# A change to a kernel

A Trainium2 kernel in Tile. Each change is traced through the code before it is run; then its result is given, and at the end why.

## The inputs

From the reference program:

~~~python
kernel_name = 'mk_gnn_resnorm_d2_gnn_r8_920a73'
~~~

The reference program's inputs, by name, type and shape:

~~~text
x: float32 [6250, 160]
src: int32 [200000]
dst: int32 [200000]
edge_attr_10: float32 [200000, 10]
edge_attr_4: float32 [200000, 4]
node_vec1: float32 [6250, 1]
L0_gnn_W1: float32 [64, 64]
L0_gnn_W2: float32 [32, 64]
L0_gnn_W3: float32 [64, 32]
L0_gnn_W4: float32 [32, 32]
L0_gnn_W5: float32 [32, 32]
L0_gnn_Ws: float32 [64, 64]
L0_gnn_Wv: float32 [32, 32]
L1_gnn_W_si0: float32 [64, 64]
L1_gnn_W_si1: float32 [32, 32]
L1_gnn_W_l1_0: float32 [64, 64]
L1_gnn_W_l1_1: float32 [32, 32]
L1_gnn_W_l2_00: float32 [64, 64]
L1_gnn_W_l2_10: float32 [32, 64]
L1_gnn_W_l2_01: float32 [64, 32]
L1_gnn_W_l2_11: float32 [32, 32]
L1_gnn_W_fc1: float32 [10, 100]
L1_gnn_W_fc2: float32 [100, 192]
~~~

## The kernel

This version passes the check below. Parts that the changes do not touch are left out, as marked.

~~~python
import math
from contextlib import ExitStack
import concourse.bass as bass
import concourse.tile as tile
from concourse import bass_isa, mybir
from concourse.bass import ds
from concourse.masks import make_identity
from concourse._compat import with_exitstack
F32 = mybir.dt.float32
BF16 = mybir.dt.bfloat16
I32 = mybir.dt.int32
AF = mybir.ActivationFunctionType
ALU = mybir.AluOpType
AX = mybir.AxisListType
PSUM = bass.MemoryType.PSUM
P = 128
N = 6250
E = 200000
D = 160
M0, M1 = 64, 32
J = 4
CH = P * J
NCH = -(-E // CH)
NB = -(-N // P)
EPS = 1e-5
UNROLL = 4
# ... lines 27 to 30 left out
LIN_S = 1.0 / math.sqrt(M0)
LIN_V = 1.0 / math.sqrt(M1)
FC_SCALE = math.sqrt(2.0) / math.sqrt(10.0) / math.sqrt(100.0)
L2_SCALE = 0.5 / math.sqrt(M0 + M1) / math.sqrt(16.0)
W = 40
NW = N + W + 2
GRING = 8
def closing(b):
    f = math.sqrt(min(1.0, P * (b + 1) / N))
    return min(NCH - 1, math.ceil((E * f + 5.0 * math.sqrt(E * f * (1.0 - f))) / CH) - 1)
@with_exitstack
def gnn_kernel(ctx: ExitStack, tc: tile.TileContext, x, src, dst, ea, sh, avec,
               w1t, w2t, w3t, w4t, w5t, ws, wv, wsi0, wsi1, wl10, wl11,
               w00, w10, w01, w11, wfc1, wfc2, out):
    nc = tc.nc
    weights = (w1t, w2t, w3t, w4t, w5t, ws, wv, wsi0, wsi1, wl10, wl11, w00, w10, w01, w11, wfc1, wfc2)
    keep = ctx.enter_context(tc.tile_pool(name="keep", bufs=1))
    rel = keep.tile([P, NCH, J], F32, name="rel")
    srcs = keep.tile([P, NCH, J], I32, name="srcs")
    low = keep.tile([1, NCH + 1], I32, name="low")
    fits = keep.tile([1, 1], I32, name="fits")
    with tc.tile_pool(name="ends", bufs=1) as ep:
        dsts = ep.tile([P, NCH, J], I32, name="dsts")
        closed = ep.tile([1, NCH], F32, name="closed")
        nc.vector.memset(closed, 0.0)
        for b in range(NB):
            if closing(b) < NCH - 1:
                nc.vector.memset(closed[:, closing(b) + 1:], float(P * (b + 1)))
        nc.sync.dma_start(dsts, dst)
        nc.scalar.dma_start(srcs, src)
        nc.vector.tensor_copy(rel, dsts)
        mm = ep.tile([P, 2, NCH], F32, name="mm")
# ... lines 63 to 65 left out
        mx = ep.tile([P, 2, NCH], F32, name="mx")
        nc.gpsimd.partition_all_reduce(mx.rearrange("p a c -> p (a c)"), mm.rearrange("p a c -> p (a c)"),
                                       P, bass_isa.ReduceOp.max)
        nc.vector.tensor_tensor(rel, rel, mx[:, 1, :, None].to_broadcast([P, NCH, J]), op=ALU.add)
        nc.vector.memset(low, 0)
        lowf = ep.tile([1, NCH], F32, name="lowf")
        nc.vector.tensor_scalar(lowf, mx[0:1, 1, :], -1.0, 0.0, op0=ALU.mult, op1=ALU.max)
        nc.vector.tensor_scalar(low[:, 0:NCH], lowf, float(N), None, op0=ALU.min)
        far = ep.tile([1, 4], F32, name="far")
        span = ep.tile([1, NCH], F32, name="span")
# ... lines 76 to 80 left out
        lim = ep.tile([1, 4], F32, name="lim")
# ... lines 82 to 87 left out
    with tc.If(go > 0) as both:
        windowed(tc, x, srcs, rel, low, ea, sh, avec, *weights, out)
    with both.Else():
        general(tc, x, srcs, dst, ea, sh, avec, *weights, out)
@with_exitstack
def windowed(ctx: ExitStack, tc: tile.TileContext, x, srcs, rel, low, ea, sh, avec,
             w1t, w2t, w3t, w4t, w5t, ws, wv, wsi0, wsi1, wl10, wl11,
             w00, w10, w01, w11, wfc1, wfc2, out):
    nc = tc.nc
    const = ctx.enter_context(tc.tile_pool(name="const", bufs=1))
    dram = ctx.enter_context(tc.tile_pool(name="dram", bufs=1, space=bass.MemoryType.DRAM))
    ytab = dram.tile([N, D], F32, name="ytab")
    btab = dram.tile([N, D], F32, name="btab")
    accA = const.tile([P, 4, NW], F32, name="accA")
    accB = const.tile([P, NW], F32, name="accB")
    ident = const.tile([P, P], F32, name="ident")
    iota = const.tile([P, W], F32, name="iota")
    nc.gpsimd.iota(iota, pattern=[[1, W]], base=0, channel_multiplier=0,
                   allow_small_or_imprecise_dtypes=True)
    make_identity(nc, ident)
    eps = const.tile([P, 1], F32, name="eps")
    nc.vector.memset(eps, EPS)
    a_sb = const.tile([P, NB], F32, name="a_sb")
    nc.sync.dma_start(a_sb, avec)
    wb = const.tile([P, 5, D], F32, name="wb")
    wn = const.tile([P, 2 * D], F32, name="wn")
    wn2 = const.tile([M1, 2 * D], F32, name="wn2")
    wc = const.tile([P, 5, D], F32, name="wc")
    fc1 = const.tile([P, 100], F32, name="fc1")
    fc2 = const.tile([100, 192], F32, name="fc2")
    def clear():
        for k in range(4):
            nc.vector.memset(accA[:, k, :], 0.0)
        nc.vector.memset(accB, 0.0)
    def sums(layer, table, gp, hp, sp):
        with ExitStack() as s:
            wp = s.enter_context(tc.tile_pool(name=f"w{layer}", bufs=2))
            np_ = s.enter_context(tc.tile_pool(name=f"n{layer}", bufs=2))
            po = s.enter_context(tc.tile_pool(name=f"po{layer}", bufs=1, space=PSUM))
            if not layer:
                pn = s.enter_context(tc.tile_pool(name="pn", bufs=1, space=PSUM))
            pa = s.enter_context(tc.tile_pool(name=f"pa{layer}", bufs=2 if layer else 4, space=PSUM))
            if layer:
                xp = s.enter_context(tc.tile_pool(name="xp", bufs=2))
                ph_ = s.enter_context(tc.tile_pool(name="ph", bufs=1, space=PSUM))
                pp = s.enter_context(tc.tile_pool(name="pp", bufs=2, space=PSUM))
            s.enter_context(tc.manual_schedule())
            G, S, SH, ET, H, M, PA, AT, RAW = {}, {}, {}, {}, {}, {}, {}, {}, {}
            def load(c):
                g = G[c] = gp.tile([P, J, D], F32, name="g")
                for j in range(J):
                    nc.gpsimd.indirect_dma_start(
                        out=g[:, j, :], out_offset=None, in_=table,
                        in_offset=bass.IndirectOffsetOnAxis(ap=srcs[:, c, j:j + 1], axis=0))
                if c % 4 == 0 and layer:
                    n = min(4, NCH - c)
                    et = ET[c // 4] = xp.tile([P, 4, CH // 2], F32, name="et")
                    part = ea[:, c * CH:(c + n) * CH].rearrange("f (c h e) -> f c h e", c=n, h=2)
                    for r in range(2):
                        nc.sync.dma_start(et[64 * r:64 * r + 10, :n, :], part[:, :, r, :])
                if c == 0:
                    attributes(0)
                if c % 32 == 12:
                    attributes(c // 32 + 1)
            def attributes(b):
                n = min(32, NCH - 32 * b)
                if n <= 0:
                    return
                raw = RAW[b] = hp.tile([P, 512], F32, name="raw", bufs=1)
                if n < 32:
                    nc.vector.memset(raw, 0.0)
                for q in range(4):
                    nc.sync.dma_start(raw[32 * q:32 * q + n, :],
                                      sh[32 * b:32 * b + n, 32 * q:32 * q + 32, :].rearrange("c p f -> c (p f)"))
            def turn(b):
                if b in RAW:
                    SH[b] = hp.tile([P, 16, 32], F32, name="sh")
                    nc.vector.transpose(SH[b], RAW.pop(b).rearrange("r (p f) -> r f p", f=16))
            def onehot(c):
                if c == 0:
                    turn(0)
                if c % 32 == 20:
                    turn(c // 32 + 1)
                oh = po.tile([P, J, W], F32, name="oh")
                nc.vector.tensor_tensor(oh, iota[:, None, :].to_broadcast([P, J, W]),
                                        rel[:, c, :, None].to_broadcast([P, J, W]), op=ALU.is_equal)
                S[c] = sp.tile([P, J, 4, W], F32, name="S")
                attr = SH[c // 32][:, :, c % 32].rearrange("p (j k) -> p j k", j=J)
                nc.vector.tensor_tensor(S[c], oh[:, :, None, :].to_broadcast([P, J, 4, W]),
                                        attr[:, :, :, None].to_broadcast([P, J, 4, W]), op=ALU.mult)
            def hidden(c):
                ph = ph_.tile([100, 2, CH], F32, name="ph")
                for r in range(2):
                    nc.tensor.matmul(ph[:, r, 0:CH // 2], fc1[64 * r:64 * r + 10, :],
                                     ET[c // 4][64 * r:64 * r + 10, c % 4, :], start=True, stop=True)
                H[c] = wp.tile([100, J, P], F32, name="h")
                nc.scalar.activation(H[c].rearrange("f j (r p) -> f j r p", r=2),
                                     ph[:, :, 0:CH // 2].rearrange("f r (p j) -> f j r p", j=J),
                                     AF.Relu, scale=FC_SCALE)
            def message(c):
                m = M[c] = wp.tile([P, J, 320], F32, name="m")
                h = H.pop(c)
                for q in range(0, J, 2):
                    pw = pp.tile([P, 2, 192], F32, name="pw")
                    for j in range(2):
                        nc.tensor.matmul(pw[:, j, :], h[:, q + j, :], fc2, start=True, stop=True)
                    y = G[c][:, q:q + 2, :]
                    thirds = m[:, q:q + 2, 0:288].rearrange("p j (d u) -> p j d u", d=3)
                    nc.vector.tensor_tensor(
                        thirds[:, :, 0:2, 32:96], pw[:, :, 0:128].rearrange("p j (a u) -> p j a u", a=2),
                        y[:, :, None, 0:64].to_broadcast([P, 2, 2, 64]), op=ALU.mult)
                    y1 = y[:, :, 64:160].rearrange("p j (d u) -> p j d u", d=3)
                    nc.vector.tensor_tensor(
                        thirds[:, :, :, 0:32], y1,
                        pw[:, :, None, 128:160].to_broadcast([P, 2, 3, 32]), op=ALU.mult)
                    nc.vector.tensor_tensor(
                        m[:, q:q + 2, 224:320].rearrange("p j (d u) -> p j d u", d=3), y1,
                        pw[:, :, None, 160:192].to_broadcast([P, 2, 3, 32]), op=ALU.mult)
            def repeat(c):
                M[c] = wp.tile([P, J, P], F32, name="r", bufs=3)
                nc.scalar.activation(M[c].rearrange("p j (k f) -> p j k f", k=4),
                                     G[c][:, :, None, 128:160].to_broadcast([P, J, 4, 32]), AF.Copy)
            def matmuls(c):
                one = S.pop(c)
                if layer:
                    t = M.pop(c)
                    ab = PA[c] = pa.tile([P, 7, W], F32, name="ab")
                    parts = [(ab[:, 4, :], slice(0, 128), slice(0, 1)),
                             (ab[:, 0:4, :], slice(128, 256), slice(0, 4)),
                             (ab[0:64, 5:7, :], slice(256, 320), slice(2, 4))]
                    for o, f, k in parts:
                        for j in range(J):
                            nc.tensor.matmul(o, t[:, j, f], one[:, j, k, :], start=(j == 0), stop=(j == J - 1),
                                             skip_group_check=True)
                else:
                    t, r = G[c], M.pop(c)
                    ab = PA[c] = pa.tile([P, 8, W], F32, name="ab")
                    for j in range(J):
                        nc.tensor.matmul(ab[:, 0:4, :], t[:, j, 0:128], one[:, j, :, :],
                                         start=(j == 0), stop=(j == J - 1), skip_group_check=True)
                    for j in range(J):
                        nc.tensor.matmul(ab[:, 4:8, :], r[:, j, :], one[:, j, :, :], start=(j == 0), stop=(j == J - 1), skip_group_check=True)
                del G[c]
            def add(c):
                if c % 8 == 0:
                    n = min(8, NCH - c)
                    _, AT[c // 8] = nc.values_load_multi_w_load_instructions(
                        low[0:1, c:c + n], engines=[mybir.EngineType.DVE], min_val=0, max_val=N,
                        skip_runtime_bounds_check_because="clamped on chip")
                at = AT[c // 8][c % 8]
                ab = PA.pop(c)
                def into(rows, k, part):
                    v = accA[rows, k, ds(at, W)] if k is not None else accB[rows, ds(at, W)]
                    nc.vector.tensor_tensor(v, v, part, op=ALU.add)
                if layer:
                    into(slice(0, 128), None, ab[:, 4, :])
                    into(slice(0, 64), slice(1, 4), ab[0:64, 1:4, :])
                    into(slice(64, 128), slice(0, 2), ab[64:128, 0:2, :])
                    for i in range(2):
                        into(slice(32 * i, 32 * i + 32), 0, ab[32 * i:32 * i + 32, 5 + i, :])
                else:
                    into(slice(0, 128), slice(0, 4), ab[:, 0:4, :])
                    for k in range(4):
                        into(slice(32 * k, 32 * k + 32), None, ab[32 * k:32 * k + 32, 4 + k, :])
            T = {}
            def rows(b):
                return min(P, N - b * P)
            def projected(name, pool, weights, b):
                r = rows(b)
                po = T[name, b] = pool.tile([P, D], F32, name=name)
                for g in range(5):
                    lhs = accA[:, g, b * P:b * P + r] if g < 4 else accB[:, b * P:b * P + r]
                    nc.tensor.matmul(po[:r], lhs, weights[:, g, :], start=(g == 0), stop=(g == 4))
            def deviation(b):
                r = rows(b)
                sd = T["sd", b] = np_.tile([P, 1], F32, name="sd")
                nc.scalar.activation(sd[:r], T["mv", b][:r, 1:2], AF.Sqrt, bias=eps[:r])
            def moments(b, z):
                r = rows(b)
                stats = np_.tile([P, 6], F32, name="stats")
                nc.vector.bn_stats(stats[:r], z[:r])
                mv = T["mv", b] = np_.tile([P, 2], F32, name="mv")
                nc.vector.bn_aggr(mv[:r], stats[:r])
            def normed(name, b):
                r = rows(b)
                rs = np_.tile([P, 1], F32, name="rs")
                nc.vector.reciprocal(rs[:r], T.pop(("sd", b))[:r])
                o = T[name, b] = np_.tile([P, D], F32, name=name)
                nc.vector.tensor_scalar(o[:r], T.pop(("z", b))[:r], T.pop(("mv", b))[:r, 0:1], rs[:r],
                                        op0=ALU.subtract, op1=ALU.mult)
            def fetch(b):
                xt = T["xt", b] = np_.tile([P, D], F32, name="xt")
                nc.sync.dma_start(xt[:rows(b)], x[b * P:b * P + rows(b), :])
            def project(b):
                projected("ph", pn, wb, b)
            def rectify(b):
                r = rows(b)
                rl = T["rl", b] = np_.tile([P, D], F32, name="rl")
                nc.scalar.activation(rl[:r], T.pop(("ph", b))[:r], AF.Relu)
                for k in range(4):
                    nc.vector.memset(accA[:, k, b * P:b * P + r], 0.0)
                nc.vector.memset(accB[:, b * P:b * P + r], 0.0)
            def residual(b):
                r = rows(b)
                z = T["z", b] = np_.tile([P, D], F32, name="z")
                nc.vector.scalar_tensor_tensor(z[:r], T.pop(("xt", b))[:r], 2.0, T.pop(("rl", b))[:r],
                                               op0=ALU.mult, op1=ALU.add)
                moments(b, z)
            def turned(b):
                r = rows(b)
                x1 = T["x1", b]
                xp = T["xp", b] = pn.tile([P, 2, P], F32, name="xp")
                nc.tensor.transpose(xp[:, 0, :r], x1[:r, 0:P], ident[:r, :r])
                nc.tensor.transpose(xp[:M1, 1, :r], x1[:r, P:D], ident[:r, :r])
            def kept(b):
                r = rows(b)
                xp = T.pop(("xp", b))
                xT = T["xT", b] = np_.tile([P, 2, P], F32, name="xT")
                nc.scalar.activation(xT[:, 0, :r], xp[:, 0, :r], AF.Copy)
                nc.scalar.activation(xT[:M1, 1, :r], xp[:M1, 1, :r], AF.Copy)
            def linear(b):
                r = rows(b)
                xT = T.pop(("xT", b))
                pl = T["pl", b] = pn.tile([P, 2 * D], F32, name="pl")
                nc.tensor.matmul(pl[:r], xT[:, 0, :r], wn, start=True, stop=False)
                nc.tensor.matmul(pl[:r], xT[:M1, 1, :r], wn2, start=False, stop=True)
            def written(b):
                r = rows(b)
                pl = T.pop(("pl", b))
                y = np_.tile([P, D], F32, name="y")
                nc.scalar.activation(y[:r], pl[:r, 0:D], AF.Copy, scale=a_sb[:r, b:b + 1])
                nc.scalar.dma_start(ytab[b * P:b * P + r, :], y[:r])
                base = np_.tile([P, D], F32, name="base")
                nc.vector.scalar_tensor_tensor(base[:r], pl[:r, D:2 * D], a_sb[:r, b:b + 1], T.pop(("x1", b))[:r],
                                               op0=ALU.mult, op1=ALU.add)
                nc.sync.dma_start(btab[b * P:b * P + r, :], base[:r])
            def fetch_base(b):
                base = T["base", b] = np_.tile([P, D], F32, name="base")
                nc.sync.dma_start(base[:rows(b)], btab[b * P:b * P + rows(b), :])
            def project_last(b):
                r = rows(b)
                po = T["po", b] = pp.tile([P, 2, 192], F32, name="pw").rearrange("p j u -> p (j u)")
                for g in range(5):
                    lhs = accA[:, g, b * P:b * P + r] if g < 4 else accB[:, b * P:b * P + r]
                    nc.tensor.matmul(po[:r, 0:D], lhs, wc[:, g, :], start=(g == 0), stop=(g == 4))
            def residual_last(b):
                r = rows(b)
                z = T["z", b] = np_.tile([P, D], F32, name="z")
                nc.vector.scalar_tensor_tensor(z[:r], T.pop(("po", b))[:r, 0:D], a_sb[:r, b:b + 1],
                                               T.pop(("base", b))[:r], op0=ALU.mult, op1=ALU.add)
                moments(b, z)
            def sent(b):
                normed("o", b)
                nc.sync.dma_start(out[b * P:b * P + rows(b), :], T.pop(("o", b))[:rows(b)])
            if layer:
                stages = [(load, 0), (onehot, 1), (hidden, 1), (message, 2), (matmuls, 3), (add, 4)]
                parts = [(fetch_base, 3), (project_last, 5), (residual_last, 6), (deviation, 7), (sent, 8)]
            else:
                stages = [(load, 0), (onehot, 1), (repeat, 1), (matmuls, 2), (add, 5)]
                parts = [(fetch, 4), (project, 6), (rectify, 7), (residual, 8), (deviation, 9),
                         (lambda b: normed("x1", b), 10), (turned, 11), (kept, 12), (linear, 13), (written, 14)]
            for t in range(NCH + 15):
                for f, lag in stages:
                    if 0 <= t - lag < NCH:
                        f(t - lag)
                for f, lag in parts:
                    for b in range(NB):
                        if closing(b) == t - lag:
                            f(b)
    with tc.tile_pool(name="wp", bufs=1) as wp, tc.tile_pool(name="wpp", bufs=2, space=PSUM) as wpp:
        for w in (wb, wn, wn2, wc):
            nc.vector.memset(w, 0.0)
        for r in range(2):
            nc.scalar.dma_start(fc1[64 * r:64 * r + 10, :], wfc1)
        nc.scalar.dma_start(fc2, wfc2)
        wss = wp.tile([M0, M0], F32, name="wss")
        nc.sync.dma_start(wss, ws)
        wvs = wp.tile([M1, M1], F32, name="wvs")
        nc.sync.dma_start(wvs, wv)
        def product(name, wt, right, scale):
            k, m = wt.shape
            n = right.shape[1]
            ts = wp.tile([k, m], F32, name=name + "_t")
            nc.sync.dma_start(ts, wt)
            pp = wpp.tile([m, n], F32, name="pp")
            nc.tensor.matmul(pp, ts, right, start=True, stop=True)
            r = wp.tile([m, n], F32, name=name + "_s")
            nc.scalar.activation(r, pp, AF.Copy, scale=scale)
            return r
        p1 = product("p1", w1t, wss, C0 * LIN_S)
# ... lines 378 to 380 left out
        p5 = product("p5", w5t, wvs, C1 * INV6 * LIN_V)
        def put(k, block, half, w, vec, sign=1.0):
            g, r = (k, block) if block < 4 else (4, k)
            cols = slice(0, M0) if vec is None else slice(M0 + M1 * vec, M0 + M1 * (vec + 1))
            nc.vector.tensor_scalar(wb[32 * r:32 * r + 32, g, cols], w[32 * half:32 * half + 32, :],
                                    sign, None, op0=ALU.mult)
        for half in range(2):
            put(0, half, half, p1, None)
            for i in range(3):
                put(i + 1, half, half, p3, i)
        for i in range(3):
            put(0, 2 + i, 0, p4, i)
# ... lines 393 to 395 left out
        for o, (w_0, w_1) in enumerate(((wl10, wl11), (wsi0, wsi1))):
            nc.sync.dma_start(wn[0:M0, o * D:o * D + M0], w_0)
            for i in range(2):
                nc.sync.dma_start(wn[M0 + M1 * i:M0 + M1 * (i + 1),
                                     o * D + M0 + M1 * i:o * D + M0 + M1 * (i + 1)], w_1)
            nc.sync.dma_start(wn2[:, o * D + 128:o * D + 160], w_1)
        nc.vector.tensor_scalar(wn[0:M0, :], wn[0:M0, :], LIN_S, None, op0=ALU.mult)
        nc.vector.tensor_scalar(wn[M0:P, :], wn[M0:P, :], LIN_V, None, op0=ALU.mult)
        nc.vector.tensor_scalar(wn2, wn2, LIN_V, None, op0=ALU.mult)
        vec = [slice(M0 + M1 * i, M0 + M1 * (i + 1)) for i in range(3)]
        nc.scalar.dma_start(wc[32:96, 4, 0:M0], w00)
        for r, g, i in ((0, 4, 0), (96, 4, 1), (64, 0, 2)):
            nc.scalar.dma_start(wc[r:r + 32, g, vec[i]], w11)
        for i in range(3):
            nc.scalar.dma_start(wc[0:M0, 1 + i, vec[i]], w01)
        for r, g in ((96, 1), (0, 0), (32, 0)):
            nc.scalar.dma_start(wc[r:r + 32, g, 0:M0], w10)
        nc.vector.tensor_scalar(wc, wc, L2_SCALE, None, op0=ALU.mult)
        for r, g in ((96, 1), (0, 0), (32, 0)):
            nc.vector.tensor_scalar(wc[r:r + 32, g, 0:M0], wc[r:r + 32, g, 0:M0], INV3, None, op0=ALU.mult)
    clear()
    with tc.tile_pool(name="g", bufs=GRING) as gp, tc.tile_pool(name="sh", bufs=2) as hp, \
            tc.tile_pool(name="S", bufs=3) as sp:
# ... lines 419 to 421 left out
def general(ctx: ExitStack, tc: tile.TileContext, x, srcs, dst, ea, sh, avec,
            w1t, w2t, w3t, w4t, w5t, ws, wv, wsi0, wsi1, wl10, wl11,
            w00, w10, w01, w11, wfc1, wfc2, out):
    nc = tc.nc
    const = ctx.enter_context(tc.tile_pool(name="any_const", bufs=1))
    dram = ctx.enter_context(tc.tile_pool(name="any_dram", bufs=1, space=bass.MemoryType.DRAM))
    ytab = dram.tile([N, D], F32, name="ytab")
    dsts = const.tile([P, NCH, J], I32, name="dsts")
    nc.sync.dma_start(dsts, dst)
    a_sb = const.tile([P, NB], F32, name="a_sb")
    nc.sync.dma_start(a_sb, avec)
    ident = const.tile([P, P], F32, name="ident")
    make_identity(nc, ident)
    iota = const.tile([P, P], F32, name="iota")
    nc.gpsimd.iota(iota, pattern=[[1, P]], base=0, channel_multiplier=0,
                   allow_small_or_imprecise_dtypes=True)
    blk = const.tile([P, NB], F32, name="blk")
    nc.gpsimd.iota(blk, pattern=[[P, NB]], base=0, channel_multiplier=0,
                   allow_small_or_imprecise_dtypes=True)
    zl = const.tile([P, P], BF16, name="zl")
    nc.vector.memset(zl, 0.0)
    zr = const.tile([P, 512], BF16, name="zr")
    nc.vector.memset(zr, 0.0)
    eps = const.tile([P, 1], F32, name="eps")
    nc.vector.memset(eps, EPS)
    bnd = const.tile([1, 2, NB], I32, name="bnd")
    with tc.tile_pool(name="any_rng", bufs=1) as rp, tc.tile_pool(name="any_rngp", bufs=1, space=PSUM) as rpp:
        dstf = rp.tile([P, NCH, J], F32, name="dstf")
        nc.vector.tensor_copy(dstf, dsts)
        mm = rp.tile([P, 2, NCH], F32, name="mm")
# ... lines 452 to 454 left out
        mx = rp.tile([P, 2, NCH], F32, name="mx")
        nc.gpsimd.partition_all_reduce(mx.rearrange("p a c -> p (a c)"), mm.rearrange("p a c -> p (a c)"),
                                       P, bass_isa.ReduceOp.max)
        ends = rp.tile([P, 2], F32, name="ends")
        nc.gpsimd.iota(ends[:, 0:1], pattern=[[0, 1]], base=0, channel_multiplier=P,
                       allow_small_or_imprecise_dtypes=True)
        nc.vector.tensor_scalar(ends[:, 1:2], ends[:, 0:1], -1.0, float(-P), op0=ALU.mult, op1=ALU.add)
        cs = rp.tile([P, 2, NCH], F32, name="cs")
        nc.gpsimd.iota(cs[:, 0, :], pattern=[[1, NCH]], base=1, channel_multiplier=0,
                       allow_small_or_imprecise_dtypes=True)
        nc.vector.tensor_scalar(cs[:, 1, :], cs[:, 0, :], -1.0, float(NCH + 1), op0=ALU.mult, op1=ALU.add)
        t = rp.tile([P, NCH], F32, name="t")
        nc.vector.tensor_scalar(t, mx[:, 1, :], ends[:, 1:2], None, op0=ALU.is_gt)
        touch = rp.tile([P, NCH], F32, name="touch")
        nc.vector.scalar_tensor_tensor(touch, mx[:, 0, :], ends[:, 0:1], t, op0=ALU.is_ge, op1=ALU.mult)
        nc.vector.tensor_mul(cs, cs, touch[:, None, :].to_broadcast([P, 2, NCH]))
        far = rp.tile([P, 2], F32, name="far")
        nc.vector.tensor_reduce(far, cs, AX.X, ALU.max)
        st = rp.tile([P, 2], F32, name="st")
        nc.vector.tensor_scalar(st[:, 0:1], far[:, 1:2], -1.0, float(NCH), op0=ALU.mult, op1=ALU.add)
        nc.vector.tensor_sub(st[:, 1:2], far[:, 0:1], st[:, 0:1])
        nc.vector.tensor_scalar(st[:, 1:2], st[:, 1:2], 0.0, None, op0=ALU.max)
        nc.vector.tensor_scalar(st[:, 0:1], st[:, 0:1], float(NCH - 1), None, op0=ALU.min)
        for i in range(2):
            pt = rpp.tile([1, P], F32, name="pt")
            nc.tensor.transpose(pt, st[:, i:i + 1], ident)
            nc.vector.tensor_copy(bnd[:, i, :], pt[:, :NB])
    wb = const.tile([P, 5, D], F32, name="wb")
    nc.vector.memset(wb, 0.0)
    wn = const.tile([P, 2 * D], F32, name="wn")
    nc.vector.memset(wn, 0.0)
    wn2 = const.tile([M1, 2 * D], F32, name="wn2")
    nc.vector.memset(wn2, 0.0)
    wc = const.tile([P, 4, D], F32, name="wc")
    nc.vector.memset(wc, 0.0)
    fc1 = const.tile([10, 100], F32, name="fc1")
    nc.scalar.dma_start(fc1, wfc1)
    fc2 = const.tile([100, 192], F32, name="fc2")
    nc.scalar.dma_start(fc2, wfc2)
    with tc.tile_pool(name="any_wp", bufs=1) as wp, tc.tile_pool(name="any_wpp", bufs=2, space=PSUM) as wpp:
        wss = wp.tile([M0, M0], F32, name="wss")
        nc.sync.dma_start(wss, ws)
        wvs = wp.tile([M1, M1], F32, name="wvs")
        nc.sync.dma_start(wvs, wv)
        def product(name, wt, right, scale):
            k, m = wt.shape
            n = right.shape[1]
            ts = wp.tile([k, m], F32, name=name + "_t")
            nc.sync.dma_start(ts, wt)
            pp = wpp.tile([m, n], F32, name="pp")
            nc.tensor.matmul(pp, ts, right, start=True, stop=True)
            r = wp.tile([m, n], F32, name=name + "_s")
            nc.scalar.activation(r, pp, AF.Copy, scale=scale)
            return r
        p1 = product("p1", w1t, wss, C0 * LIN_S)
# ... lines 510 to 512 left out
        p5 = product("p5", w5t, wvs, C1 * INV6 * LIN_V)
        def put(k, block, half, w, vec, sign=1.0):
            g, r = divmod(5 * k + block, 4)
            cols = slice(0, M0) if vec is None else slice(M0 + M1 * vec, M0 + M1 * (vec + 1))
            nc.vector.tensor_scalar(wb[32 * r:32 * r + 32, g, cols], w[32 * half:32 * half + 32, :],
                                    sign, None, op0=ALU.mult)
        for half in range(2):
            put(0, half, half, p1, None)
            for i in range(3):
                put(i + 1, half, half, p3, i)
        for i in range(3):
            put(0, 2 + i, 0, p4, i)
# ... lines 525 to 527 left out
        for o, (w_0, w_1) in enumerate(((wl10, wl11), (wsi0, wsi1))):
            nc.sync.dma_start(wn[0:M0, o * D:o * D + M0], w_0)
            for i in range(2):
                nc.sync.dma_start(wn[M0 + M1 * i:M0 + M1 * (i + 1),
                                     o * D + M0 + M1 * i:o * D + M0 + M1 * (i + 1)], w_1)
            nc.sync.dma_start(wn2[:, o * D + 128:o * D + 160], w_1)
        nc.vector.tensor_scalar(wn[0:M0, :], wn[0:M0, :], LIN_S, None, op0=ALU.mult)
        nc.vector.tensor_scalar(wn[M0:P, :], wn[M0:P, :], LIN_V, None, op0=ALU.mult)
        nc.vector.tensor_scalar(wn2, wn2, LIN_V, None, op0=ALU.mult)
        def place(block, half, w, vec):
            g, r = divmod(block, 4)
            cols = slice(0, M0) if vec is None else slice(M0 + M1 * vec, M0 + M1 * (vec + 1))
            nc.scalar.dma_start(wc[32 * r:32 * r + 32, g, cols], w[32 * half:32 * half + 32, :])
        for half in range(2):
# ... lines 542 to 554 left out
    base = const.tile([P, NB, D], F32, name="base")
    def sums(layer, table, acc):
        width = acc.shape[2]
        banks = -(-width // 512)
        with ExitStack() as s:
            pipe_pool = s.enter_context(tc.tile_pool(name=f"any_pipe{layer}", bufs=1))
            work = s.enter_context(tc.tile_pool(name=f"any_work{layer}", bufs=3))
            ps_acc = s.enter_context(tc.tile_pool(name=f"any_psa{layer}", bufs=1, space=PSUM))
            ps_w = s.enter_context(tc.tile_pool(name=f"any_psw{layer}", bufs=2, space=PSUM)) if layer else None
            with tc.For_i(0, NB, 1) as b:
# ... lines 565 to 568 left out
                ids = work.tile([P, P], F32, name="ids", bufs=1)
                first = work.tile([P, 1], F32, name="first", bufs=1)
                nc.vector.tensor_copy(first, blk[:, ds(b, 1)])
                nc.vector.tensor_scalar(ids, iota, first, None, op0=ALU.add)
                ps = ps_acc.tile([P, banks, 512], F32, name="ps")
                for k in range(banks):
                    nc.tensor.matmul(ps[:, k, :], zl, zr, start=True, stop=False, skip_group_check=True)
                def chunk(i):
                    return nc.s_assert_within(lo + i, 0, NCH - 1,
                                              skip_runtime_bounds_check_because="lo + n is at most NCH")
                def load(pipe, i):
                    c = chunk(i)
                    idx = pipe.intermediate_tile([P, J], I32, name="idx")
                    nc.gpsimd.tensor_copy(idx, srcs[:, ds(c, 1), :].rearrange("p a j -> p (a j)"))
                    g = [pipe.intermediate_tile([P, D], F32, name=f"g{j}") for j in range(J)]
                    for j in range(J):
                        nc.gpsimd.indirect_dma_start(
                            out=g[j], out_offset=None, in_=table,
                            in_offset=bass.IndirectOffsetOnAxis(ap=idx[:, j:j + 1], axis=0))
                    s4 = pipe.intermediate_tile([P, J, 4], F32, name="s4")
                    nc.sync.dma_start(s4.rearrange("p j k -> p (j k)"),
                                      sh[ds(c, 1), :, :].rearrange("c p f -> p (c f)"))
                    r = (idx, s4, *g)
                    if layer:
                        et = pipe.intermediate_tile([10, CH], F32, name="et")
                        nc.sync.dma_start(et, ea[:, ds(c * CH, CH)])
                        r = (et,) + r
                    return r
                def compute(pipe, i, r):
# ... lines 598 to 601 left out
                    df = work.tile([P, J], F32, name="df")
                    nc.vector.tensor_copy(df, dsts[:, ds(c, 1), :].rearrange("p a j -> p (a j)"))
                    if layer:
                        ph = ps_w.tile([100, CH], F32, name="ph")
                        nc.tensor.matmul(ph, fc1, et, start=True, stop=True)
                        h = work.tile([100, CH], F32, name="h", bufs=2)
                        nc.scalar.activation(h, ph, AF.Relu, scale=FC_SCALE)
                        hv = h.rearrange("f (p j) -> f j p", j=J)
                    for j in range(J):
                        oh = work.tile([P, P], F32, name="oh")
                        nc.vector.tensor_scalar(oh, ids, df[:, j:j + 1], None, op0=ALU.is_equal)
                        os = work.tile([P, 4, P], F32, name="os")
# ... lines 614 to 617 left out
                        if layer:
                            pw = ps_w.tile([P, 192], F32, name="pw")
# ... lines 620 to 640 left out
    def messages(pw, y, work):
        m = work.tile([P, 384], F32, name="m")
        blocks = m[:, 160:384].rearrange("p (a f) -> p a f", f=32)
        y1 = y[:, M0:].rearrange("p (d u) -> p d u", d=3)
        nc.vector.tensor_mul(m[:, 0:64], pw[:, 0:64], y[:, 0:64])
        nc.vector.tensor_mul(m[:, 64:160].rearrange("p (d u) -> p d u", d=3), y1,
                             pw[:, None, 128:160].to_broadcast([P, 3, 32]))
        nc.vector.tensor_mul(blocks[:, 2:5:2, :], pw[:, 64:128].rearrange("p (a f) -> p a f", a=2),
                             y[:, 0:64].rearrange("p (a f) -> p a f", a=2))
        nc.vector.tensor_mul(blocks[:, 0:7:3, :], y1, pw[:, None, 160:192].to_broadcast([P, 3, 32]))
        return m
    def norm(o, z, rows, pool):
        stats = pool.tile([P, 6], F32, name="stats")
        nc.vector.bn_stats(stats[:rows], z)
        mv = pool.tile([P, 2], F32, name="mv")
        nc.vector.bn_aggr(mv[:rows], stats[:rows])
        sd = pool.tile([P, 1], F32, name="sd")
        nc.scalar.activation(sd[:rows], mv[:rows, 1:2], AF.Sqrt, bias=eps[:rows])
        rs = pool.tile([P, 1], F32, name="rs")
        nc.vector.reciprocal(rs[:rows], sd[:rows])
        nc.vector.tensor_scalar(o, z, mv[:rows, 0:1], rs[:rows], op0=ALU.subtract, op1=ALU.mult)
    with tc.tile_pool(name="any_acc0p", bufs=1) as ap0:
        acc = ap0.tile([P, NB, 4 * D], F32, name="acc0")
        sums(0, x, acc)
        with tc.tile_pool(name="any_n0", bufs=3) as np_, tc.tile_pool(name="any_n0t", bufs=1, space=PSUM) as pt, \
                tc.tile_pool(name="any_n0m", bufs=2, space=PSUM) as pm:
            for b in range(NB):
                r = min(P, N - b * P)
                xt = np_.tile([P, D], F32, name="xt")
                nc.sync.dma_start(xt[:r], x[b * P:b * P + r, :])
                tp = pt.tile([P, 5, P], F32, name="tp")
                for g in range(5):
                    nc.tensor.transpose(tp[:, g, :], acc[:, b, g * P:(g + 1) * P], ident)
                at = np_.tile([P, 5, P], F32, name="at")
                nc.vector.tensor_copy(at[:, 0:2, :], tp[:, 0:2, :])
                nc.scalar.activation(at[:, 2:5, :], tp[:, 2:5, :], AF.Copy)
                ph = pm.tile([P, D], F32, name="ph")
                for g in range(5):
                    nc.tensor.matmul(ph, at[:, g, :], wb[:, g, :], start=(g == 0), stop=(g == 4))
                rl = np_.tile([P, D], F32, name="rl")
                nc.scalar.activation(rl, ph, AF.Relu)
                z = np_.tile([P, D], F32, name="z")
                nc.vector.scalar_tensor_tensor(z[:r], xt[:r], 2.0, rl[:r], op0=ALU.mult, op1=ALU.add)
                x1 = np_.tile([P, D], F32, name="x1")
                norm(x1[:r], z[:r], r, np_)
                xp = pt.tile([P, 2, P], F32, name="xp")
                nc.tensor.transpose(xp[:, 0, :r], x1[:r, 0:P], ident[:r, :r])
                nc.tensor.transpose(xp[:M1, 1, :r], x1[:r, P:D], ident[:r, :r])
                xT = np_.tile([P, 2, P], F32, name="xT")
                nc.scalar.activation(xT[:, 0, :r], xp[:, 0, :r], AF.Copy)
                nc.vector.tensor_copy(xT[:M1, 1, :r], xp[:M1, 1, :r])
                pl = pm.tile([P, 2 * D], F32, name="pl")
                nc.tensor.matmul(pl[:r], xT[:, 0, :r], wn, start=True, stop=False)
                nc.tensor.matmul(pl[:r], xT[:M1, 1, :r], wn2, start=False, stop=True)
                y = np_.tile([P, D], F32, name="y")
# ... lines 696 to 699 left out
    with tc.tile_pool(name="any_acc1p", bufs=1) as ap1:
        acc = ap1.tile([P, NB, 448], F32, name="acc1")
        sums(1, ytab, acc)
        with tc.tile_pool(name="any_n1", bufs=3) as np_, tc.tile_pool(name="any_n1t", bufs=2, space=PSUM) as pt, \
                tc.tile_pool(name="any_n1m", bufs=2, space=PSUM) as pm:
            for b in range(NB):
                r = min(P, N - b * P)
                tp = pt.tile([P, 4, P], F32, name="tp")
                at = np_.tile([P, 4, P], F32, name="at")
# ... lines 709 to 714 left out
                po = pm.tile([P, D], F32, name="po")
# ... lines 716 to 718 left out
                z = np_.tile([P, D], F32, name="z")
                nc.vector.scalar_tensor_tensor(z[:r], po[:r], a_sb[:r, b:b + 1], base[:r, b, :],
                                               op0=ALU.mult, op1=ALU.add)
                o = np_.tile([P, D], F32, name="o")
                norm(o[:r], z[:r], r, np_)
                nc.sync.dma_start(out[b * P:b * P + r, :], o[:r])
def kernel(**inputs):
# ... lines 726 to 730 left out
    def by_component(v):
        return np.concatenate([v[:, :M0], v[:, M0:].reshape(N, M1, 3).transpose(0, 2, 1).reshape(N, 3 * M1)], 1)
    def padded(v, rows, value=0):
        return np.concatenate([v, np.full((rows - v.shape[0],) + v.shape[1:], value, v.dtype)], 0)
    def ends(v, value):
        return padded(v, ep, value).reshape(NCH, P, J).transpose(1, 0, 2)
# ... lines 737 to 753 left out
    args = [nc.dram_tensor(f"in_{k}", v.shape, mybir.dt.from_np(v.dtype), kind="ExternalInput").ap()
            for k, v in arrays.items()]
    args.append(nc.dram_tensor("out_0", (N, D), F32, kind="ExternalOutput").ap())
# ... lines 757 to 762 left out
~~~

## The check

Each version is built for the chip and then run in the instruction-level simulator with its race detector on. The run must end, and the outputs must be finite and agree with the reference within bounds. A version can fail by a data race, a semaphore race, a deadlock, NaN or inf, wrong values, a read of memory that it has not written, or a refusal by the build. The simulator fills memory that was never written with NaN and refuses most reads of bytes that still belong to an earlier tile. Tile gives a tile its slot at its first write; tiles of one tag take their slots in the order in which the code first writes them, while other ready work may be reordered; a deadlock over slots is found when the kernel is built.

## Change 1, to the kernel above

~~~diff
--- before.py
+++ after.py
@@ -130,7 +130,7 @@
             if layer:
                 xp = s.enter_context(tc.tile_pool(name="xp", bufs=2))
                 ph_ = s.enter_context(tc.tile_pool(name="ph", bufs=1, space=PSUM))
-                pp = s.enter_context(tc.tile_pool(name="pp", bufs=2, space=PSUM))
+                pp = s.enter_context(tc.tile_pool(name="pp", bufs=1, space=PSUM))
             s.enter_context(tc.manual_schedule())
             G, S, SH, ET, H, M, PA, AT, RAW = {}, {}, {}, {}, {}, {}, {}, {}, {}
             def load(c):
@@ -141,10 +141,10 @@
                         in_offset=bass.IndirectOffsetOnAxis(ap=srcs[:, c, j:j + 1], axis=0))
                 if c % 4 == 0 and layer:
                     n = min(4, NCH - c)
-                    et = ET[c // 4] = xp.tile([P, 4, CH // 2], F32, name="et")
-                    part = ea[:, c * CH:(c + n) * CH].rearrange("f (c h e) -> f c h e", c=n, h=2)
-                    for r in range(2):
-                        nc.sync.dma_start(et[64 * r:64 * r + 10, :n, :], part[:, :, r, :])
+                    et = ET[c // 4] = xp.tile([P, 4, P], F32, name="et")
+                    part = ea[:, c * CH:(c + n) * CH].rearrange("f (c h e) -> f c h e", c=n, h=4)
+                    for r in range(4):
+                        nc.sync.dma_start(et[32 * r:32 * r + 10, :n, :], part[:, :, r, :])
                 if c == 0:
                     attributes(0)
                 if c % 32 == 12:
@@ -176,58 +176,62 @@
                 nc.vector.tensor_tensor(S[c], oh[:, :, None, :].to_broadcast([P, J, 4, W]),
                                         attr[:, :, :, None].to_broadcast([P, J, 4, W]), op=ALU.mult)
             def hidden(c):
-                ph = ph_.tile([100, 2, CH], F32, name="ph")
-                for r in range(2):
-                    nc.tensor.matmul(ph[:, r, 0:CH // 2], fc1[64 * r:64 * r + 10, :],
-                                     ET[c // 4][64 * r:64 * r + 10, c % 4, :], start=True, stop=True)
+                ph = ph_.tile([100, 4, CH], F32, name="ph")
+                for r in range(4):
+                    nc.tensor.matmul(ph[:, r, 0:P], fc1[32 * r:32 * r + 10, :],
+                                     ET[c // 4][32 * r:32 * r + 10, c % 4, :], start=True, stop=True)
                 H[c] = wp.tile([100, J, P], F32, name="h")
-                nc.scalar.activation(H[c].rearrange("f j (r p) -> f j r p", r=2),
-                                     ph[:, :, 0:CH // 2].rearrange("f r (p j) -> f j r p", j=J),
+                nc.scalar.activation(H[c].rearrange("f j (r p) -> f j r p", r=4),
+                                     ph[:, :, 0:P].rearrange("f r (p j) -> f j r p", j=J),
                                      AF.Relu, scale=FC_SCALE)
-            def message(c):
-                m = M[c] = wp.tile([P, J, 320], F32, name="m")
-                h = H.pop(c)
-                for q in range(0, J, 2):
-                    pw = pp.tile([P, 2, 192], F32, name="pw")
-                    for j in range(2):
-                        nc.tensor.matmul(pw[:, j, :], h[:, q + j, :], fc2, start=True, stop=True)
-                    y = G[c][:, q:q + 2, :]
-                    thirds = m[:, q:q + 2, 0:288].rearrange("p j (d u) -> p j d u", d=3)
-                    nc.vector.tensor_tensor(
-                        thirds[:, :, 0:2, 32:96], pw[:, :, 0:128].rearrange("p j (a u) -> p j a u", a=2),
-                        y[:, :, None, 0:64].to_broadcast([P, 2, 2, 64]), op=ALU.mult)
-                    y1 = y[:, :, 64:160].rearrange("p j (d u) -> p j d u", d=3)
-                    nc.vector.tensor_tensor(
-                        thirds[:, :, :, 0:32], y1,
-                        pw[:, :, None, 128:160].to_broadcast([P, 2, 3, 32]), op=ALU.mult)
-                    nc.vector.tensor_tensor(
-                        m[:, q:q + 2, 224:320].rearrange("p j (d u) -> p j d u", d=3), y1,
-                        pw[:, :, None, 160:192].to_broadcast([P, 2, 3, 32]), op=ALU.mult)
+            def message(c, q):
+                if not q:
+                    M[c] = wp.tile([P, J, 320], F32, name="m")
+                m = M[c]
+                h = H[c] if not q else H.pop(c)
+                pw = pp.tile([P, 2, 192], F32, name="pw")
+                for j in range(2):
+                    nc.tensor.matmul(pw[:, j, :], h[:, q + j, :], fc2, start=True, stop=True)
+                y = G[c][:, q:q + 2, :]
+                thirds = m[:, q:q + 2, 0:288].rearrange("p j (d u) -> p j d u", d=3)
+                nc.vector.tensor_tensor(
+                    thirds[:, :, 0:2, 32:96], pw[:, :, 0:128].rearrange("p j (a u) -> p j a u", a=2),
+                    y[:, :, None, 0:64].to_broadcast([P, 2, 2, 64]), op=ALU.mult)
+                y1 = y[:, :, 64:160].rearrange("p j (d u) -> p j d u", d=3)
+                nc.vector.tensor_tensor(
+                    thirds[:, :, :, 0:32], y1,
+                    pw[:, :, None, 128:160].to_broadcast([P, 2, 3, 32]), op=ALU.mult)
+                nc.vector.tensor_tensor(
+                    m[:, q:q + 2, 224:320].rearrange("p j (d u) -> p j d u", d=3), y1,
+                    pw[:, :, None, 160:192].to_broadcast([P, 2, 3, 32]), op=ALU.mult)
+                if q:
+                    del G[c]
             def repeat(c):
                 M[c] = wp.tile([P, J, P], F32, name="r", bufs=3)
                 nc.scalar.activation(M[c].rearrange("p j (k f) -> p j k f", k=4),
                                      G[c][:, :, None, 128:160].to_broadcast([P, J, 4, 32]), AF.Copy)
             def matmuls(c):
-                one = S.pop(c)
-                if layer:
-                    t = M.pop(c)
-                    ab = PA[c] = pa.tile([P, 7, W], F32, name="ab")
-                    parts = [(ab[:, 4, :], slice(0, 128), slice(0, 1)),
-                             (ab[:, 0:4, :], slice(128, 256), slice(0, 4)),
-                             (ab[0:64, 5:7, :], slice(256, 320), slice(2, 4))]
-                    for o, f, k in parts:
-                        for j in range(J):
-                            nc.tensor.matmul(o, t[:, j, f], one[:, j, k, :], start=(j == 0), stop=(j == J - 1),
-                                             skip_group_check=True)
-                else:
-                    t, r = G[c], M.pop(c)
-                    ab = PA[c] = pa.tile([P, 8, W], F32, name="ab")
+                one, t, r = S.pop(c), G.pop(c), M.pop(c)
+                ab = PA[c] = pa.tile([P, 8, W], F32, name="ab")
+                for o, l in ((ab[:, 0:4, :], t[:, :, 0:128]), (ab[:, 4:8, :], r)):
                     for j in range(J):
-                        nc.tensor.matmul(ab[:, 0:4, :], t[:, j, 0:128], one[:, j, :, :],
-                                         start=(j == 0), stop=(j == J - 1), skip_group_check=True)
-                    for j in range(J):
-                        nc.tensor.matmul(ab[:, 4:8, :], r[:, j, :], one[:, j, :, :], start=(j == 0), stop=(j == J - 1), skip_group_check=True)
-                del G[c]
+                        nc.tensor.matmul(o, l[:, j, :], one[:, j, :, :], start=(j == 0), stop=(j == J - 1),
+                                         skip_group_check=True)
+            def products(c, half):
+                one, t = S[c], M[c]
+                if not half:
+                    PA[c] = pa.tile([P, 7, W], F32, name="ab")
+                ab = PA[c]
+                first = (ab[:, 4, :], slice(0, 128), slice(0, 1))
+                wide = (ab[:, 0:4, :], slice(128, 256), slice(0, 4))
+                last = (ab[0:64, 5:7, :], slice(256, 320), slice(2, 4))
+                work = ((wide, range(2, J)), (last, range(J))) if half else ((first, range(J)), (wide, range(2)))
+                for (o, f, k), tiles in work:
+                    for j in tiles:
+                        nc.tensor.matmul(o, t[:, j, f], one[:, j, k, :], start=(j == 0), stop=(j == J - 1),
+                                         skip_group_check=True)
+                if half:
+                    del S[c], M[c]
             def add(c):
                 if c % 8 == 0:
                     n = min(8, NCH - c)
@@ -340,7 +344,8 @@
                 normed("o", b)
                 nc.sync.dma_start(out[b * P:b * P + rows(b), :], T.pop(("o", b))[:rows(b)])
             if layer:
-                stages = [(load, 0), (onehot, 1), (hidden, 1), (message, 2), (matmuls, 3), (add, 4)]
+                stages = [(load, 0), (lambda c: message(c, 0), 2), (lambda c: products(c, 0), 3), (add, 4),
+                          (lambda c: message(c, 2), 2), (lambda c: products(c, 1), 3), (onehot, 1), (hidden, 1)]
                 parts = [(fetch_base, 3), (project_last, 5), (residual_last, 6), (deviation, 7), (sent, 8)]
             else:
                 stages = [(load, 0), (onehot, 1), (repeat, 1), (matmuls, 2), (add, 5)]
@@ -357,8 +362,8 @@
     with tc.tile_pool(name="wp", bufs=1) as wp, tc.tile_pool(name="wpp", bufs=2, space=PSUM) as wpp:
         for w in (wb, wn, wn2, wc):
             nc.vector.memset(w, 0.0)
-        for r in range(2):
-            nc.scalar.dma_start(fc1[64 * r:64 * r + 10, :], wfc1)
+        for r in range(4):
+            nc.scalar.dma_start(fc1[32 * r:32 * r + 10, :], wfc1)
         nc.scalar.dma_start(fc2, wfc2)
         wss = wp.tile([M0, M0], F32, name="wss")
         nc.sync.dma_start(wss, ws)
~~~

### Trace

**Step 1. The diff, hunk by hunk.**
- Pools: `pp` goes from `bufs=2` to `bufs=1` (layer 1 PSUM, tag `pw`).
- `load`: `et` becomes `[P, 4, P]`, with four DMAs to partitions 0, 32, 64 and 96.
- `hidden`: `ph` becomes `[100, 4, CH]`, with four matmuls of 128 columns and one activation over four banks.
- `message(c, q)`: the loop over `q` becomes two calls; `G[c]` is deleted at `q=2`.
- `matmuls`: serves layer 0 only. `products(c, half)` is its layer 1 counterpart in two halves, on tag `ab`.
- `stages` for layer 1: new order, with `onehot` and `hidden` last.
- `fc1`: loaded at four row groups.

**Step 2. PSUM space in layer 1.** `oh` is 4·40·4 = 640 B, one bank. `ab` is 7·40·4 = 1120 B, one bank, times 2. `ph` is 4·512·4 = 8192 B, four banks. `pw` is 2·192·4 = 1536 B, one bank, times 1. The sum is 1+2+4+1 = 8 banks of 8. `pn` opens only `if not layer`, and `wpp` has closed. It fits exactly.

**Step 3. Does the four-way hidden layer keep the edge order?** `part` splits the 512 edges of a chunk as `h=4`, e=128, so row group r holds edges 128r to 128r+127. Edge 4p+j lies in group r = p//32, and `"f r (p j) -> f j r p"` with j=4 gives local p in 0..31. `H[c]` splits its 128 as r=4, p=32. The two agree. Each matmul reads `fc1[32*r:32*r+10]` and `et[32*r:32*r+10]`, both starting at a legal row tile. The producers are the four loads of `fc1` and the four of `et`.

Four different row tiles may run at once; could they meet in one bank? The PSUM page of the Trainium skill says different row tiles must not access one bank at the same time. Here `ph[:, r, :]` has a pitch of 512 fp32 = 2048 B, so each r has its own bank. Closed by `ph_.tile([100, 4, CH], ...)`.

**Step 4. Accumulation in `ab` across the two halves.** In half 0, `first` runs j=0..3, then `wide` runs j=0 (start) and j=1. In half 1, `wide` runs j=2,3 without start, then `last` starts at j=0. All three share a bank, and a start clears that bank's written bits in the quadrants it writes. `first` is complete before `wide` starts, and `wide` is complete before `last` starts. Between halves the PE runs `message(c+1, 2)`, whose target is the `pw` bank. No start falls inside the open `wide` group, so the sums hold.

**Step 5. Lifetimes of `S`, `m`, `h` and `ab`.** At trip t, `message(t-2, 0)` creates m(t-2) while m(t-3) is in use; m(t-4) ended at trip t-1 in `products(t-4, 1)`. Two slots suffice. `onehot(t-1)` comes after `products(t-3, 1)`, so S(t-2) and S(t-1) are live, within three. `hidden(t-1)` follows `message(t-2, 2)`, which pops h(t-2); two slots suffice. ab(t-3) is created at `products(t-3, 0)` while ab(t-4) awaits `add(t-4)`: two slots. `del G[c]` at `q=2` follows the last read of g in layer 1, since `products` reads only S and M. First trips: `onehot(0)` and `hidden(0)` run at t=1 after `load(0)`, and `message(0, 0)` runs at t=2, so every dictionary entry exists.

**Step 6. Who else takes a `pw` slot?** `project_last` does: `po = T["po", b] = pp.tile([P, 2, 192], F32, name="pw")`. Its reader is `residual_last`, which does `T.pop(("po", b))[:r, 0:D]` on the vector engine. The lags are `(project_last, 5), (residual_last, 6)`, so this tile stays live from one trip into the next.

Numbers for b=0: f = sqrt(128/6250) = sqrt(0.02048), about 0.1431, and E·f is about 28622. The deviation term is 5·sqrt(28622·0.8569), about 783, so 29405/512 = 57.43 and `closing(0)` = 58−1 = 57. `project_last(0)` is at t=62 and `residual_last(0)` at t=63. NCH is 391, so at t=63 the stages run first and include `message(61, 0)`.

**Step 7. Trip 63 with one slot.** The code order is:
- t=62, parts: the PE writes po(0) into the only `pw` slot.
- t=63, stages: `message(61, 0)` has the PE write a new `pw`, then three `nc.vector.tensor_tensor` read it.
- t=63, later stages: `message(61, 2)` writes another `pw`.
- t=63, parts: `residual_last(0)` has the vector engine read po(0), which frees the slot.

The first matmul of `message(61, 0)` needs the slot of po(0), so it waits for `residual_last(0)`. That instruction stands behind the three products of `message(61, 0)` on the vector engine, and those wait for the matmul. The skill states that VectorE is strict FIFO, so in this order the wait closes on itself.

**Step 8. Does anything break the cycle?** With two slots, po(0) would hold one and `message` would reuse the other for both q. With one there is no spare. A scheduler free to move `residual_last(0)` forward could free the slot, because its inputs (`base` from `fetch_base` at lag 3, and `a_sb`) are ready. But the section is entered under `s.enter_context(tc.manual_schedule())`, which by its name keeps the written order. The lags exist to hand-order the engines, which supports that reading.

**Step 9. Middle and last blocks.** For b=47, E·f is about 198297 and the bound is 387.7 chunks, so closing is 387; `residual_last` is at t=393, and no message remains. For b=48 closing is 390, `residual_last` is at t=396, and no message remains. Every block but the last few meets the same cycle, the first at t=63.

**Step 10. Weighing.** Space, accumulation, row tiles and edge order close. The one fault is the single `pw` slot held by po across the messages of the next trip. In the written order it is a circular wait at t=63 of layer 1, to be found when slots are allocated at build. The forecast is a deadlock; the residual doubt is whether `manual_schedule` lets `residual_last` move ahead.

Verdict before the run: it deadlocks (chance of passing: 10 in 100).

### Result

The version deadlocked.

~~~text
DeadlockException: Deadlock detected!
Tile g_20203 (needed by I-20206, InstDMACopy from kernel.py::139) is waiting for a slot of tag 'g' (without tag= or offset=, a tile's tag is its name) of pool 'g' (bufs=8); all of that tag's slots are held by g_19717, g_19772, g_19833, g_19894, g_19956, g_20016, g_20071, g_20126.
Tile pw_19847 (needed by I-19848, InstMatmult from kernel.py::194) is waiting for a slot of tag 'pw' (without tag= or offset=, a tile's tag is its name) of pool 'pp' (bufs=1); all of that tag's slots are held by pw_19827.
If the tiles on a line above must be live at the same time, raise bufs= for their tag or give some of them another tag.
  line 762, in kernel: with tile.TileContext(nc) as tc:
~~~

## Trying a fix

Step 7 found it: pw_19827 is po(0), traced after g_19772 and before g_19833, the loads of trips 62 and 63; pw_19847 is `message(61, 0)`. The g line only follows. The read must precede that message, so `residual_last` joins `project_last` at lag 5.

~~~diff
--- before.py
+++ after.py
@@ -347,5 +347,5 @@
                 stages = [(load, 0), (lambda c: message(c, 0), 2), (lambda c: products(c, 0), 3), (add, 4),
                           (lambda c: message(c, 2), 2), (lambda c: products(c, 1), 3), (onehot, 1), (hidden, 1)]
-                parts = [(fetch_base, 3), (project_last, 5), (residual_last, 6), (deviation, 7), (sent, 8)]
+                parts = [(fetch_base, 3), (project_last, 5), (residual_last, 5), (deviation, 7), (sent, 8)]
             else:
                 stages = [(load, 0), (onehot, 1), (repeat, 1), (matmuls, 2), (add, 5)]
~~~

The list order puts `residual_last(b)` right after `project_last(b)`, so no message stands between po and its reader. `base` exists from lag 3. `z` and `mv` now live from lag 5 to 8, within their two slots, since the closings lie at least three chunks apart. PSUM stays at 8 banks. The remaining risk is a later fault in the reordered halves that the deadlock hid. Chance of passing: 90 in 100.

The patched version passed the check.

The run confirms that reading `po` before the next `message` removes the deadlock; it does not show which block met it, and the patched version was not run on a chip. The cause holds in "pw_19827 is po(0)", and so in trips 62 and 63 and in `message(61, 0)`: the holder is block 0's `po`. The patch cures the fault and gives up the one-trip distance between `project_last` and `residual_last`. By the same rule `residual_last` at lag 6 ahead of `message(c, 0)` would be another place; it was not tried.

## Why change 1 failed

The rule comes from the message: a tile waits until a slot of its tag is released, and `message` and `project_last` share the single slot through `name="pw"`. In the passing kernel `bufs=2` left a second slot for `message` while `po` held one.

The holder is a `po`: the six numbers from `pw_19827` up to `g_19833` are its tile and the five matmuls of `project_last`, the last things traced in that trip. It is block 0's. With block 0, `g_19717` is chunk 61, whose trip traces neither `et` nor `raw`, and its gap to the next `g` is 55, the same as the gap after `g_20016`, which is chunk 66 and traces none of these. This fits the holder being the `po` of block 0, the first to meet the cycle in the written order. The `g` line is likely a consequence: loads ran ahead until eight `g` tiles were held, the oldest still needed by the waiting `message`.

On a chip. The build stops while the instructions are being ordered, so no program exists and nothing reaches a chip.

The trace in hindsight. Steps 6 and 7 found the fault: one `pw` slot, held by `po` from one trip into the next. The recounted values hold: about 28622, about 783, 57.43, `closing(0)` = 57, NCH = 391, eight PSUM banks, two slots for `m`, `h` and `ab`.

Step 9's "Every block but the last few meets the same cycle" holds: blocks 47 and 48 have `residual_last` at t=393 and t=396, after the last message (t=392), so in the written order exactly two blocks escape. Its "the first at t=63", and the same trip in steps 7 and 10, fit the message: the reported holder is block 0's `po`, traced in trip 62.

Step 8 rested on a guess about `manual_schedule`; the result shows that `residual_last` was not moved ahead in time at the reported block. The trace did not foresee the blocked `g` ring. It named no second fault, and the pass of the patched version, which keeps the reordered halves and the four-way hidden layer, showed none.

To carry over. When a PSUM pool's `bufs` is lowered, list every user of the tag, including functions that borrow it by name. Check in the written order that each tile's last reader comes before the next request for that slot. Where it comes later, on an engine behind work that waits for that request, the wait closes on itself in the written order, as at block 0.
